# A change to a kernel

A Trainium2 kernel in raw Bass. Each change is traced through the code before it is run; then its result is given, and at the end why.

## The inputs

The reference program's inputs, by name, type and shape:

~~~text
x: float32 [50000, 64]
src: int32 [25000]
dst: int32 [25000]
edge_attr_2: float32 [25000, 2]
edge_attr_3: float32 [25000, 3]
L0_gnn_W1: float32 [25, 64, 64]
L0_gnn_root1: float32 [64, 64]
L0_gnn_bias1: float32 [64]
L0_gnn_W2: float32 [25, 64, 64]
L0_gnn_root2: float32 [64, 64]
L0_gnn_bias2: float32 [64]
L1_gnn_Wd1: float32 [3, 64]
L1_gnn_bd1: float32 [64]
L1_gnn_g1: float32 [64]
L1_gnn_b1: float32 [64]
L1_gnn_Wd2: float32 [64, 64]
L1_gnn_bd2: float32 [64]
L1_gnn_g2: float32 [64]
L1_gnn_b2: float32 [64]
L1_gnn_W1: float32 [64, 64]
L1_gnn_W2: float32 [64, 64]
L1_gnn_W3: float32 [64, 64]
~~~

## The kernel

This version passes the check below. Parts that the changes do not touch are left out, as marked.

~~~python
from contextlib import ExitStack
import concourse.bass as bass
from concourse import mybir
F32 = mybir.dt.float32
BF16 = mybir.dt.bfloat16
I32 = mybir.dt.int32
ALU = mybir.AluOpType
ACT = mybir.ActivationFunctionType
AX = mybir.AxisListType.X
P = 128
C = 64
K = 5
TPG = 4
EG = TPG * P
NPP = 8
NG = P * NPP
KC = 3
KO = K * C
# ... lines 19 to 21 left out
EPS = 1e-5
class Group:
# ... lines 24 to 32 left out
    def times(self, per, plus=0):
        if self.h is None:
            return per * self.off + plus
        return self.h * (2 * per) + (per * self.off + plus)
    def uses(self, per):
        if self.h is None:
            return per * (self.off // 2 + 1)
        return self.h * per + per * (self.off // 2 + 1)
    def within(self, n):
        return self.h is not None or 0 <= self.off < n
# ... lines 43 to 51 stand in the diff
def wait_fill(eng, sems, g, per):
    value = g.uses(per)
    if not isinstance(value, int) or value > 0:
        eng.wait_ge(sems[g.parity], value)
def build(nc, a, out):
    E = a["src"].shape[0]
    N = a["x"].shape[0]
    EGROUPS = -(-E // EG)
    NGROUPS = -(-N // NG)
# ... lines 61 to 66 stand in the diff
    FULL1 = E // P - P
    REST = E % P
    with ExitStack() as ctx:
        def sb(name, shape, dt=F32):
            return ctx.enter_context(nc.sbuf_tensor(name, shape, dt))
        def sem(name):
            return ctx.enter_context(nc.semaphore(name))
        def pair(name):
# ... lines 75 to 80 stand in the diff
        T1n = T1.rearrange("(n two) c -> n (two c)", two=2)
        T2n = T2.rearrange("(n two) c -> n (two c)", two=2)
        ident = sb("ident", [P, P])
        zero = sb("zero", [P, C])
# ... lines 85 to 93 stand in the diff
        dstI = sb("dstI", [P, TILES], I32)
        halfI = sb("halfI", [P, TILES], I32)
# ... lines 96 to 103 stand in the diff
            def __init__(self, start=0):
                self.at = start
            def take(self, shape, dt=F32):
                n = 1
                for d in shape[1:]:
                    n *= d
                words = n // 2 if dt == BF16 else n
                v = arena[0:shape[0], self.at:self.at + words]
                self.at += words
                assert self.at <= ARENA
                if dt != F32:
                    v = v.bitcast(dt)
                if len(shape) == 2:
                    return v
                if len(shape) == 3:
                    return v.rearrange("p (a b) -> p a b", a=shape[1])
                return v.rearrange("p (a b c) -> p a b c", a=shape[1], b=shape[2])
        first = Arena()
        rows_i = first.take([P, 4, 2 * P], I32)
        rows_f = first.take([P, 4, 2 * P])
        rows_r = first.take([P, 2 * P], BF16)
        ends_r = first.take([P, 2 * P])
        begins_r = first.take([P, 2 * P])
        ea2 = first.take([P, 2, P * 2])
        ea3 = first.take([P, 2, P * 3])
# ... lines 129 to 135 stand in the diff
        srow = [sb(f"srow{i}", [P, TPG, C]) for i in (0, 1)]
        lnc = sb("lnc", [P, 2 * TPG, C])
        lnq = sb("lnq", [P, 2 * TPG, C])
        lns = sb("lns", [P, 8, 2 * TPG])
        a0r = sb("a0r", [P, TPG, K])
# ... lines 141 to 152 stand in the diff
        agg = [conv_mem.take([C, EG]) for _ in (0, 1)]
        att_mem = Arena()
        x1 = [att_mem.take([P, 2 * TPG, C]) for _ in (0, 1)]
        xn = att_mem.take([P, TPG, 2 * C])
        pp, d0, lm, dm = (att_mem.take([P, EG]) for _ in range(4))
# ... lines 158 to 164 stand in the diff
            cols = slice(b * P, b * P + width)
            for q, t in ((0, srcI), (1, dstI), (2, outI), (3, halfI)):
                turns.append((rows_f[:, q, b * P:b * P + P], t[:, cols]))
            for c in (0, 1):
                turns.append((ea2[:, b, :].rearrange("t (p c) -> t c p", c=2)[:, c], vcol[:, c, cols]))
            for c in (0, 1, 2):
                turns.append((ea3[:, b, :].rearrange("t (p c) -> t c p", c=3)[:, c], E3x[:, cols, c]))
# ... lines 172 to 178 stand in the diff
        s_w = sem("weights_loaded")
        s_id = sem("ident_built")
        s_prep = sem("rows_prepared")
# ... lines 182 to 215 stand in the diff
            return {
                "gathered": pair(f"c{n}_gathered"), "scattered": pair(f"c{n}_scattered"),
                "gidx": steps(f"c{n}_gidx", "copy"), "sidx": steps(f"c{n}_sidx", "copy"),
                "front": steps(f"c{n}_front", front), "froot": steps(f"c{n}_froot", "root"),
                "pe": steps(f"c{n}_pe", "t0 t1 m0 t2 m1 t3 m2 m3"),
# ... lines 221 to 223 left out
                "at": steps(f"c{n}_at", "at"), "row": steps(f"c{n}_row", "row"),
# ... lines 225 to 227 left out
                "n2": steps(f"c{n}_n2", "out" if n == 1 else "acc out"),
            }
        cs = {1: conv_sems(1), 2: conv_sems(2)}
        at = {
            "gathered": pair("a_gathered"), "scattered": pair("a_scattered"),
# ... lines 233 to 239 stand in the diff
            "fin": steps("a_fin", "rec y out"),
        }
        def scatter_done(eng, s):
            for par in (0, 1):
                eng.wait_ge(s["scattered"][par], 16 * TPG * ((G + 1 - par) // 2))
        def node_stores_done(eng, s, per):
            for par in (0, 1):
                eng.wait_ge(s["nstore"][par], per * ((G + 1 - par) // 2))
        @block.sync
        def _(sp):
            sp.wait_ge(s_mem, 7)
# ... lines 251 to 277 left out
            sp.dma_start(restart_d[0:P * P].rearrange("(t p) -> t p", p=P), rows_r[:, 0:P]).then_inc(s_rst, 16)
            sp.dma_start(restart_d[P * P:TILES * P].rearrange("(t p) -> t p", p=P),
                         rows_r[0:ROWS1, P:2 * P]).then_inc(s_rst, 16)
# ... lines 281 to 286 stand in the diff
                             zero[0:ZP, :].unsqueeze(1).broadcast_to([ZP, N // ZP, C])).then_inc(s_zero, 16)
            def node_rows(view, g):
# ... lines 289 to 295 stand in the diff
                    n = g + 1
                    wait(sp, s["n1"], n - 2, "cen")
# ... lines 298 to 331 left out
        def _(pool):
            pool.memset(ident[:, :], 0.0).then_inc(s_id, 1)
            pool.wait_ge(s_id, 1)
            pool.affine_select(out=ident[:, :], in_=ident[:, :], compare_op=ALU.not_equal, fill=1.0, base=0,
                               pattern=[[-1, P]], channel_multiplier=1).then_inc(s_id, 1)
# ... lines 337 to 352 left out
            def conv(s, table, width, target, read):
                def step(g):
                    if (g + 2).within(G):
                        n = g + 2
                        wait(pool, s["gidx"], n, "copy")
                        wait(pool, s["front"], n - 2, read)
                        pool.sem_inc(pool_gate, 1)
                        gather(n, s, table, width, 1)
                    if (g - 1).within(G):
                        n = g - 1
                        if n.h is None and n.off == 0:
                            pool.wait_ge(s_zero, 32)
                        wait(pool, s["sidx"], n, "copy")
                        wait(pool, s["row"], n, "row")
                        pool.sem_inc(pool_gate, 1)
                        scatter(n, s, target, half_bound)
# ... lines 369 to 375 left out
            def step(g):
                if (g + 2).within(G):
                    n = g + 2
                    wait(pool, at["gidx"], n, "dst")
                    wait(pool, at["ln"], n - 2, "adds")
                    pool.sem_inc(pool_gate, 1)
                    gather(n, at, T2n, 2 * C, 2)
                if (g - 2).within(G):
                    n = g - 2
                    wait(pool, at["sidx"], n, "copy")
                    wait(pool, at["fin"], n, "out")
                    pool.sem_inc(pool_gate, 1)
                    scatter(n, at, out, out_bound)
# ... lines 389 to 391 left out
        def _(act):
            act.wait_ge(s_mem, 7)
            for i in (0, 1):
                W = a[f"L0_gnn_W{i + 1}"]
                for k0 in range(K):
                    lo = C * (k0 % 2)
                    act.dma_start(Wk[i][lo:lo + C, k0 // 2],
                                  W.rearrange("(k1 k0) i o -> k0 i k1 o", k0=K)[k0]).then_inc(s_w, 16)
                for q in (0, 1):
                    act.dma_start(root[i][C * q:C * q + C, C * q:C * q + C], a[f"L0_gnn_root{i + 1}"])\
# ... lines 402 to 450 stand in the diff
                    if (g + 2).within(G):
                        e = g + 2
                        wait_fill(act, s["gathered"], e - 2, 16 * TPG)
                        act.activation(gidx[e.parity][:, 0:TPG], tiles_of(srcI, e), ACT.Copy)\
                            .then_inc(s["gidx"].sem, 1)
                    if (g - 1).within(G):
                        e = g - 1
                        wait_fill(act, s["scattered"], e - 2, 16 * TPG)
                        act.activation(sidx[e.parity][:, :], tiles_of(halfI, e), ACT.Copy)\
                            .then_inc(s["sidx"].sem, 1)
                    if n == 1 and (g + 1).within(G):
                        wait(act, s["front"], g + 1, "eps")
                        act.activation(lns[:, 3, 0:TPG], lns[:, 2, 0:TPG], ACT.Sqrt).then_inc(s["froot"].sem, 1)
                    if n == 1 and g.within(G):
                        wait(act, s["n1"], g, "eps")
                        act.activation(nst[:, 3, :], nst[:, 2, :], ACT.Sqrt).then_inc(s["nroot"].sem, 1)
                    if g.within(G):
                        for j in range(TPG):
                            wait(act, s["pe"], g, f"t{j}")
                            act.activation(ZT[j % 2][:, :, :], bank[j % 2][:, 0:KC * P], ACT.Relu)\
                                .then_inc(s["zt"].sem, 1)
                    if (g - 1).within(G):
                        e = g - 1
                        wait(act, s["at"], e, "at")
                        act.activation(srow[e.parity][:, :, :], bank[5][:, 0:TPG * C], ACT.Copy)\
                            .then_inc(s["row"].sem, 1)
                    if g.within(G):
                        wait(act, s["npe"], g, "nt")
                        act.activation(nhT[:, :], bank[6][:, :], ACT.Relu).then_inc(s["nact"].sem, 1)
# ... lines 480 to 482 left out
            def step(g):
                if (g + 2).within(G):
                    e = g + 2
                    wait_fill(act, at["gathered"], e - 2, 32 * TPG)
                    for k, t in ((0, srcI), (1, dstI)):
                        act.activation(gidx[e.parity][:, k * TPG:(k + 1) * TPG], tiles_of(t, e), ACT.Copy)\
                            .then_inc(at["gidx"].sem, 1)
                if (g - 1).within(G):
                    e = g - 1
                    wait_fill(act, at["scattered"], e - 2, 16 * TPG)
# ... lines 493 to 501 stand in the diff
                    wait(act, at["s2"], g - 1, "scan")
                    act.activation(pp[:, :], lm[:, :], ACT.Exp).then_inc(at["exp"].sem, 1)
                    wait(act, at["s1"], g, "cut")
                    act.activation(d0[:, :], dm[:, :], ACT.Exp).then_inc(at["exp"].sem, 1)
            each(act, step, 2, 1)
        @block.tensor
        def _(pe):
            pe.wait_ge(s_id, 2)
            pe.wait_ge(s_prep, PREP)
            for n, (v, _) in enumerate(turns):
                if n >= 8:
                    pe.wait_ge(s_col, n - 7)
                pe.transpose(bank[n % 8][:, 0:P], v, ident[:, :]).then_inc(s_tr, 1)
# ... lines 515 to 547 stand in the diff
                    wait(pe, s["front"], g, f"z{j}")
                    if j < 2:
# ... lines 550 to 552 left out
                    for c in range(KC):
                        tr = pe.transpose(bank[j % 2][:, c * P:c * P + P], Z[g.parity][:, j, c * P:c * P + P],
                                          ident[:, :])
                    tr.then_inc(s["pe"].sem, 1)
                def product(g, j):
# ... lines 558 to 562 left out
                    for c in range(KC):
                        mm = pe.matmul(bank[2 + j % 2][:, 0:KO], ZT[j % 2][:, c, :],
                                       Wk[n - 1][:, c].rearrange("p k o -> p (k o)"),
                                       start=(c == 0), stop=(c == KC - 1))
                    mm.then_inc(s["pe"].sem, 1)
                def step(g):
# ... lines 569 to 577 left out
                    if (g - 1).within(G):
                        e = g - 1
                        wait(pe, s["scan"], e, "agg")
                        wait(pe, s["row"], e - 1, "row")
                        pe.sem_inc(pe_gate, 1)
                        for j in range(TPG):
                            tr = pe.transpose(bank[5][:, j * C:j * C + C], agg[e.parity][:, j * P:j * P + P],
                                              ident[0:C, 0:C])
                        tr.then_inc(s["at"].sem, 1)
                    if g.within(G):
# ... lines 588 to 590 left out
                        for q in range(4):
                            tr = pe.transpose(bank[6][:, q * P:q * P + P],
                                              nh[:, 2 * q:2 * q + 2, :].rearrange("p t c -> p (t c)"), ident[:, :])
                        tr.then_inc(s["npe"].sem, 1)
                        wait(pe, s["nact"], g, "nts")
                        wait(pe, s["n2"], g - 1, "out" if n == 1 else "acc")
                        for q in range(4):
                            mm = pe.matmul(bank[7][:, q * P:q * P + P], nhT[:, q * P:q * P + P], root[n - 1][:, :],
                                           start=True, stop=True)
                        mm.then_inc(s["npe"].sem, 1)
                        wait(pe, s["comb"], g, "msg")
                        wait(pe, s["scan"], g - 1, "agg")
                        pe.sem_inc(pe_gate, 1)
                        for j in range(TPG):
                            tr = pe.transpose(bank[4][0:C, j * P:j * P + P], msg[:, j, :], ident[:, :])
                        tr.then_inc(s["mt"].sem, 1)
# ... lines 607 to 613 stand in the diff
                    wait(pe, at["s2"], e, "scan")
                    wait(pe, at["fin"], e - 2, "y")
                    for j in range(TPG):
                        tr = pe.transpose(bank[6 + e.parity][:, j * P:j * P + P], sums[e.parity][:, j * P:j * P + P],
                                          ident[:, :])
                    tr.then_inc(at["rt"].sem, 1)
                if (g + 1).within(G):
                    e = g + 1
                    wait(pe, at["ln"], e, "xn")
                    wait(pe, at["xts"], e - 2, "xts")
                    pe.sem_inc(pe_gate, 1)
                    for j in range(TPG):
                        tr = pe.transpose(bank[e.parity][:, j * P:j * P + P],
                                          xn[:, j], ident[:, :])
                    tr.then_inc(at["xt"].sem, 1)
                if g.within(G):
                    wait(pe, at["xts"], g, "xts")
                    for b, W, reader, name in ((2, Wqk, "s1", "lm"), (4, Wv, "s2", "pv")):
# ... lines 632 to 641 stand in the diff
        def _(dve):
            V_ = nc.vector
            V_.memset(rows_i[:, 0], 0).then_inc(s_mem, 1)
            V_.memset(rows_i[:, 1], int(SKIP)).then_inc(s_mem, 1)
            V_.memset(rows_i[:, 2:4], -1).then_inc(s_mem, 1)
# ... lines 647 to 656 stand in the diff
            def prep(ins):
                nonlocal n
# ... lines 659 to 661 left out
            dve.wait_ge(s_mem, 7)
# ... lines 663 to 674 left out
            for k, (_, dest) in enumerate(turns):
                dve.wait_ge(s_tr, k + 1)
                width = dest.shape[1]
                V_.tensor_copy(dest, bank[k % 8][:, 0:width]).then_inc(s_col, 1)
            n = len(turns)
            def col(ins):
                nonlocal n
                ins.then_inc(s_col, 1)
                n += 1
                dve.wait_ge(s_col, n)
            dve.wait_ge(s_col, n)
            for d, A in ((0, A0), (1, A1)):
                for k in range(K):
                    col(V_.tensor_scalar(hat[:, :], vcol[:, d, :], float(K - 1), -float(k), ALU.mult, ALU.add))
                    col(V_.tensor_scalar(hat2[:, :], hat[:, :], -1.0, 1.0, ALU.mult, ALU.add))
                    col(V_.scalar_tensor_tensor(out=hat[:, :], in0=hat[:, :], scalar=1.0, in1=hat2[:, :],
                                                op0=ALU.add, op1=ALU.min))
# ... lines 692 to 697 stand in the diff
                V_.tensor_scalar(st[:, 1, 0:n], st[:, 0, 0:n], -1.0 / C, None, ALU.mult).then_inc(s.sem, 1)
                wait(dve, s, g, "mean")
                V_.tensor_tensor(cbuf, src, st[:, 1, 0:n].unsqueeze(2).broadcast_to([P, n, C]), ALU.add)\
                    .then_inc(s.sem, 1)
                wait(dve, s, g, "cen")
                V_.tensor_tensor(qbuf, cbuf, cbuf, ALU.mult).then_inc(s.sem, 1)
                wait(dve, s, g, "sq")
                V_.tensor_reduce(st[:, 0, 0:n], qbuf, AX, ALU.add).then_inc(s.sem, 1)
                wait(dve, s, g, "var")
                V_.tensor_scalar(st[:, 2, 0:n], st[:, 0, 0:n], 1.0 / C, EPS, ALU.mult, ALU.add).then_inc(s.sem, 1)
            def root_of(g, s, roots, name, n, st):
# ... lines 709 to 740 stand in the diff
                f, c_, n1, n2 = s["front"], s["comb"], s["n1"], s["n2"]
                def front(g):
                    wait_fill(dve, s["gathered"], g, 16 * TPG)
                    c = lnc[:, 0:TPG, :]
# ... lines 745 to 756 left out
                    for j in range(TPG):
# ... lines 758 to 760 left out
                        V_.tensor_tensor(Z[g.parity][:, j, 0:KO].rearrange("p (k c) -> p k c", c=C),
                                         lnc[:, j:j + 1, :].broadcast_to([P, K, C]),
                                         w.unsqueeze(2).broadcast_to([P, K, C]), ALU.mult).then_inc(f.sem, 1)
                def scan(g):
                    wait(dve, s["mt"], g, "mt")
                    wait(dve, s["at"], g - 2, "at")
                    wait(dve, s["scan"], g - 1, "agg")
# ... lines 768 to 770 left out
                def combine(g):
                    for j in range(TPG):
                        wait(dve, s["pe"], g, f"m{j}")
                        V_.tensor_tensor(V[:, j].rearrange("p (k o) -> p k o", o=C), bank[2 + j % 2][:, 0:KO].rearrange("p (k o) -> p k o", o=C),
                                         A1[:, bass.ds(g.times(TPG, j), 1), :].rearrange("p t k -> p (t k)")
                                         .unsqueeze(2).broadcast_to([P, K, C]), ALU.mult).then_inc(c_.sem, 1)
# ... lines 777 to 792 left out
                def node_out(g):
# ... lines 794 to 797 left out
                    if n == 2:
                        V_.tensor_tensor(o, r, nx[g.parity][:, :, :], ALU.add).then_inc(n2.sem, 1)
# ... lines 800 to 803 left out
                def step(g):
                    if (g + 1).within(G):
                        front(g + 1)
                    if (g - 1).within(G):
                        node_out(g - 1)
                    if g.within(G):
                        node_in(g)
                    if (g - 1).within(G):
                        scan(g - 1)
                    if g.within(G):
                        combine(g)
                each(dve, step, 1, 1)
            conv(1)
# ... lines 817 to 823 stand in the diff
                X = x1[g.parity]
                wait(dve, fin, g - 2, "out")
                for slot, k, name in ((0, 1, "addd"), (1, 0, "adds")):
                    V_.tensor_tensor(X.rearrange("p (t e) c -> p t e c", e=2)[:, :, slot, :], gath[g.parity][:, :, k, 0:C], gath[g.parity][:, :, k, C:2 * C],
                                     ALU.add).then_inc(ln.sem, 1)
# ... lines 829 to 831 left out
                wait(dve, ln, g, "eps")
                v, y, t, u = (lns[:, k, :] for k in (2, 4, 5, 6))
                V_.tensor_scalar(t.bitcast(I32), v.bitcast(I32), 1, None, ALU.arith_shift_right).then_inc(ln.sem, 1)
                wait(dve, ln, g, "shift")
# ... lines 836 to 838 left out
                for i in range(3):
                    for c, args in (("a", (t, y, y, ALU.mult)), ("b", (u, t, v, ALU.mult)), ("c", None),
                                    ("d", (y, y, t, ALU.mult))):
                        wait(dve, ln, g, last)
                        if args is None:
                            V_.tensor_scalar(t, u, -0.5, 1.5, ALU.mult, ALU.add).then_inc(ln.sem, 1)
# ... lines 845 to 848 left out
                wait(dve, at["xt"], g - 1, "xt")
                V_.tensor_tensor(xn.rearrange("p t (e c) -> p (t e) c", e=2), lnc[:, :, :],
                                 y.unsqueeze(2).broadcast_to([P, 2 * TPG, C]), ALU.mult).then_inc(ln.sem, 1)
            def softmax(g):
                q1, q2 = bank[2 + g.parity], bank[4 + g.parity]
                mx, before = mb[g.parity], mb[1 - g.parity]
                wait(dve, s1, g - 1, "step")
                V_.tensor_copy(mx[:, 0:1], before[:, EG:EG + 1]).then_inc(s1.sem, 1)
# ... lines 857 to 863 left out
                V_.tensor_tensor(lm[:, :], q1[:, :], mx[:, 1:EG + 1], ALU.subtract).then_inc(s1.sem, 1)
                V_.tensor_tensor(dm[:, :], mx[:, 0:EG], mx[:, 1:EG + 1], ALU.subtract).then_inc(s1.sem, 1)
                wait(dve, s1, g, "step")
                V_.tensor_tensor(dm[:, :], dm[:, :], cut, ALU.add).then_inc(s1.sem, 1)
                wait(dve, at["exp"], g, "p")
                wait(dve, at["q"], g, "q2")
                V_.tensor_tensor(pp[C:P, :], pp[C:P, :], q2[C:P, :], ALU.mult).then_inc(s2.sem, 1)
# ... lines 871 to 885 left out
            def step(g):
                if (g - 1).within(G):
                    finish(g - 1)
                if (g + 1).within(G):
                    ends(g + 1)
                if g.within(G):
                    softmax(g)
# ... lines 893 to 912 left out
~~~

## The check

Each version is built for the chip and then run in the instruction-level simulator with its race detector on. The run must end, and the outputs must be finite and agree with the reference within bounds. A version can fail by a data race, a semaphore race, a deadlock, NaN or inf, wrong values, a read of memory that it has not written, or a refusal by the build. The simulator fills memory that was never written with NaN and refuses most reads of bytes that still belong to an earlier tile. The race detector takes semaphore waits and drains, with what follows from them, as order. Queue order serves between TensorE's matmuls and transposes, except in the row-tile case below; on another engine it does not order a compute instruction's write after an earlier compute instruction's read, whatever the distance. It also counts as data races, when nothing orders them, two engines on one PSUM bank and 32-partition quadrant, reads included; two matmuls from different row tiles of one tiling mode into one bank and quadrant; and two Pool instructions in which different Q7 cores both read or both write the same 16 partitions, the cores being counted from each operand's start partition. A wait on an engine's compute instruction covers its earlier compute instructions. Most reads of SBUF or PSUM bytes last written under another tensor's name are refused, padding included.

## Change 1, to the kernel above

~~~diff
--- before.py
+++ after.py
@@ -43,9 +43,12 @@
 class Steps:
     def __init__(self, sem, names):
         self.sem, self.names = sem, names.split()
-    def at(self, g, name):
+    def at(self, g, name=None):
+        if name is None:
+            assert len(self.names) == 1
+            name = self.names[0]
         return g.times(len(self.names), self.names.index(name) + 1)
-def wait(eng, steps, g, name):
+def wait(eng, steps, g, name=None):
     value = steps.at(g, name)
     if not isinstance(value, int) or value > 0:
         eng.wait_ge(steps.sem, value)
@@ -61,6 +64,8 @@
     assert EGROUPS == NGROUPS and EGROUPS % 2 == 1
     G = EGROUPS
     TILES = G * TPG
+    MT = 2 * TPG
+    MG = -(-TILES // MT)
     TAILP = (N - (NGROUPS - 1) * NG) // NPP
     assert TAILP * NPP == N - (NGROUPS - 1) * NG
     ROWS1 = TILES - P
@@ -75,6 +80,8 @@
             return [sem(name + "_even"), sem(name + "_odd")]
         def steps(name, names):
             return Steps(sem(name), names)
+        def signals(prefix, names):
+            return {n: steps(f"{prefix}_{n}", n) for n in names.split()}
         T1 = nc.dram_tensor("T1", (2 * N, C), F32, kind="Internal").ap()
         T2 = nc.dram_tensor("T2", (2 * N, C), F32, kind="Internal").ap()
         restart_d = nc.dram_tensor("restart_d", (TILES * P,), BF16, kind="Internal").ap()
@@ -85,9 +92,12 @@
         Wk = [sb(f"Wk{i}", [P, KC, K, C]) for i in (1, 2)]
         root = [sb(f"rootpair{i}", [P, P]) for i in (1, 2)]
         bias = [sb(f"bias{i}r", [P, C]) for i in (1, 2)]
-        Wd1 = sb("Wd1quad", [4 * TPG, TPG, C])
-        Wd2 = sb("Wd2pair", [P, P])
-        mrow = {n: sb(f"{n}r", [P, C]) for n in ("g1", "b1", "bd2", "g2", "b2")}
+        Wd1 = sb("Wd1blocks", [4 * MT, MT, C])
+        Wd2 = sb("Wd2blocks", [P, 2, C])
+        bd2 = sb("bd2r", [P, 1, C])
+        mcol = {n: sb(f"{n}c", [P, 1]) for n in ("g1", "b1", "g2", "b2")}
+        wsum = sb("wsum", [P, 2, MT])
+        spread = sb("spread", [P, 2, P])
         Wqk = sb("Wqk", [P, 2, C])
         Wv = sb("Wv", [P, 2, C])
         srcI = sb("srcI", [P, TILES], I32)
@@ -96,8 +106,8 @@
         outI = sb("outI", [P, TILES], I32)
         A0 = sb("A0", [P, TILES, K])
         A1 = sb("A1", [P, TILES, K])
-        E3x = sb("E3x", [P, TILES, 4])
-        D = sb("D", [P, TILES, C])
+        E3x = sb("E3x", [P, MG * MT, 4])
+        DT = sb("DT", [P, MG * MT // 2, P])
         restart = sb("restart", [P, TILES * P], BF16)
         arena = sb("arena", [P, ARENA])
         class Arena:
@@ -129,7 +139,9 @@
         vcol = first.take([P, 2, TILES])
         hat = first.take([P, TILES])
         hat2 = first.take([P, TILES])
-        e3s = sb("e3s", [P, TPG, 4])
+        mc = Arena().take([P, MG * MT, C])
+        mst = sb("mst", [P, 3, MG * MT])
+        e3s = [sb(f"e3s{i}", [P, MT * 4]) for i in (0, 1)]
         gath = [sb(f"gath{i}", [P, TPG, 2, 2 * C]) for i in (0, 1)]
         gidx = [sb(f"gidx{i}", [P, 2 * TPG], I32) for i in (0, 1)]
         sidx = [sb(f"sidx{i}", [P, TPG], I32) for i in (0, 1)]
@@ -141,12 +153,16 @@
         msg = sb("msg", [P, TPG, C])
         nhT = sb("nhT", [P, 4 * P])
         nst = sb("nst", [P, 4, NPP])
+        flat = [t.rearrange("p a b c -> p (a b c)") for t in gath]
+        mx = [t[:, 0:MT * C] for t in flat]
+        mg = [t[:, MT * C:2 * MT * C] for t in flat]
+        mq = [lnc, lnq]
+        e3T = [nhT[0:4 * MT, i * P:i * P + P] for i in (0, 1)]
         conv_mem = Arena()
         nx = [conv_mem.take([P, NPP, C]) for _ in (0, 1)]
         nt = [conv_mem.take([P, NPP, 2 * C]) for _ in (0, 1)]
         no = [conv_mem.take([P, NPP, C]) for _ in (0, 1)]
         nln, nq, nh = (conv_mem.take([P, NPP, C]) for _ in range(3))
-        assert conv_mem.at >= first.at
         V = conv_mem.take([P, TPG, K * C])
         ZT = [conv_mem.take([P, KC, P]) for _ in (0, 1)]
         Z = [conv_mem.take([P, TPG, KC * P]) for _ in (0, 1)]
@@ -158,7 +174,6 @@
         mb = [att_mem.take([P, EG + 1]) for _ in (0, 1)]
         sums = [att_mem.take([P, EG]) for _ in (0, 1)]
         rec = att_mem.take([P, TPG, C])
-        DD = [att_mem.take([P, TPG, 2 * C]) for _ in (0, 1)]
         XT = [att_mem.take([P, EG]) for _ in (0, 1)]
         turns = []
         for b, width in ((0, P), (1, ROWS1)):
@@ -172,7 +187,7 @@
         PREP = 7
         COLS = len(turns) + 2 * K * 4
         ROW_LOADS = 16 * 19
-        WEIGHTS = 16 * (2 * (K + 3) + 2 * TPG + 8 + len(mrow))
+        WEIGHTS = 16 * (2 * (K + 3) + 2 * MT + 8 + 1 + 2 * len(mcol))
         bank = [ctx.enter_context(nc.psum_tensor(f"bank{i}", [P, 512], F32)) for i in range(8)]
         s_mem = sem("memsets")
         s_rows = sem("rows_loaded")
@@ -182,34 +197,30 @@
         s_tr = sem("rows_turned")
         s_col = sem("columns_stored")
         s_neg = sem("W2_negated")
+        s_wc = sem("weights_centred")
         s_rst = sem("restarts_written")
         s_rsb = sem("restarts_spread")
         s_zero = sem("halves_zeroed")
         pool_gate, pe_gate, sp_gate = sem("pool_gate"), sem("pe_gate"), sem("sp_gate")
         block = ctx.enter_context(nc.Block())
-        def each(eng, step, before, after):
+        def each(eng, step, before, after, n=G, ahead=2):
             first = 3
-            pairs = (G - 1 - 2 - first + 1) // 2
+            pairs = (n - ahead - first) // 2
             for g in range(-before, first):
                 step(Group(None, g))
             with eng.Fori(0, pairs) as h:
                 step(Group(h, first))
                 step(Group(h, first + 1))
-            for g in range(first + 2 * pairs, G + after):
+            for g in range(first + 2 * pairs, n + after):
                 step(Group(None, g))
         def tiles_of(t, g):
             return t[:, bass.ds(g.times(TPG), TPG)]
-        m = {
-            "act": steps("mlp1_act", "copy turned root"),
-            "pe": steps("mlp1_pe", "turn product"),
-            "dve": steps("mlp1_dve", "sum mean cen sq var eps rstd norm scale shift"),
-        }
-        m2 = {
-            "act": steps("mlp2_act", "copy turned root"),
-            "pe": steps("mlp2_pe", "turn product"),
-            "dve": steps("mlp2_dve", "bias sum mean cen sq var eps rstd norm scale shift"),
-        }
-        s_gelu = sem("gelu_done")
+        m1 = signals("mlp1", "copy turn turned product square keep var")
+        m2 = signals("mlp2", "norm turn gelu product keep square var")
+        m3 = signals("mlp3", "norm turn gelu")
+        s_mvar, s_mroot = sem("mlp_variances"), sem("mlp_roots")
+        def end_of(eng, steps_, n=G):
+            eng.wait_ge(steps_.sem, n * len(steps_.names))
         def conv_sems(n):
             front = "sum mean cen sq var eps rstd a0r z0 z1 z2 z3" if n == 1 else "h z0 z1 z2 z3"
             node = "sum mean cen sq var eps rstd xn" if n == 1 else "xn"
@@ -233,7 +244,7 @@
             "gidx": steps("a_gidx", "src dst"), "sidx": steps("a_sidx", "copy"),
             "ln": steps("a_ln", "addd adds sum mean cen sq var eps shift seed "
                         + " ".join(f"n{i}{c}" for i in range(3) for c in "abcd") + " xn"),
-            "xt": steps("a_xt", "xt"), "xts": steps("a_xts", "dd xts"),
+            "xt": steps("a_xt", "xt"), "xts": steps("a_xts", "xts"),
             "q": steps("a_q", "q1 q2"),
             "s1": steps("a_s1", "carry max lm step cut"), "exp": steps("a_exp", "p d0"),
             "s2": steps("a_s2", "pv scan"), "rt": steps("a_rt", "rt"),
@@ -281,6 +292,7 @@
             sp.wait_ge(s_rst, 32)
             sp.dma_start(restart[:, :], restart_d.rearrange("(a e) -> a e", a=1).broadcast_to([P, TILES * P]))\
                 .then_inc(s_rsb, 16)
+            sp.wait_ge(s_w, WEIGHTS)
             ZP = 80
             for T in (T1, T2):
                 sp.dma_start(T.rearrange("(p r two) c -> two p r c", p=ZP, two=2)[1],
@@ -289,7 +301,7 @@
                 if g.h is None and g.off == NGROUPS - 1:
                     return view[(NGROUPS - 1) * NG:N].rearrange("(p j) c -> p j c", j=NPP), TAILP
                 return view[bass.ds(g.times(NG), NG)].rearrange("(p j) c -> p j c", j=NPP), P
-            sp.wait_ge(s_col, COLS)
+            end_of(sp, m3["norm"], MG)
             s = cs[1]
             def step1(g):
                 if (g + 1).within(G):
@@ -402,49 +414,64 @@
                         .then_inc(s_w, 16)
                 act.dma_start(bias[i][:, :], a[f"L0_gnn_bias{i + 1}"].rearrange("(a c) -> a c", a=1)
                               .broadcast_to([P, C])).then_inc(s_w, 16)
-            for j in range(TPG):
+            for j in range(MT):
                 act.dma_start(Wd1[4 * j:4 * j + 3, j, :], a["L1_gnn_Wd1"]).then_inc(s_w, 16)
                 act.dma_start(Wd1[4 * j + 3:4 * j + 4, j, :], a["L1_gnn_bd1"].rearrange("(a c) -> a c", a=1))\
                     .then_inc(s_w, 16)
             for q in (0, 1):
-                act.dma_start(Wd2[C * q:C * q + C, C * q:C * q + C], a["L1_gnn_Wd2"]).then_inc(s_w, 16)
+                act.dma_start(Wd2[C * q:C * q + C, q, :], a["L1_gnn_Wd2"]).then_inc(s_w, 16)
                 act.dma_start(Wqk[0:C, q, :], a["L1_gnn_W1"]).then_inc(s_w, 16)
                 act.dma_start(Wqk[C:P, q, :], a["L1_gnn_W2"]).then_inc(s_w, 16)
                 act.dma_start(Wv[C:P, q, :], a["L1_gnn_W3"]).then_inc(s_w, 16)
-            for n, t in mrow.items():
-                act.dma_start(t[:, :], a[f"L1_gnn_{n}"].rearrange("(a c) -> a c", a=1).broadcast_to([P, C]))\
-                    .then_inc(s_w, 16)
+                for n, t in mcol.items():
+                    act.dma_start(t[C * q:C * q + C, :], a[f"L1_gnn_{n}"].rearrange("(c a) -> c a", a=1))\
+                        .then_inc(s_w, 16)
+            act.dma_start(bd2[:, 0, :], a["L1_gnn_bd2"].rearrange("(a c) -> a c", a=1).broadcast_to([P, C]))\
+                .then_inc(s_w, 16)
             act.wait_ge(s_w, WEIGHTS)
             nc.scalar.mul(Wqk[C:P, :, :], Wqk[C:P, :, :], -1.0).then_inc(s_neg, 1)
             act.wait_ge(s_col, COLS)
             def step(g):
-                if g.within(G):
-                    wait(act, m["pe"], g - 1, "turn")
-                    act.activation(e3s[:, :, :], tiles_of(E3x, g), ACT.Copy).then_inc(m["act"].sem, 1)
-                    wait(act, m["pe"], g, "turn")
-                    act.activation(nhT[0:16, 0:P], bank[0][0:16, 0:P], ACT.Copy).then_inc(m["act"].sem, 1)
-                    wait(act, m["dve"], g, "eps")
-                    act.activation(lns[:, 3, 0:TPG], lns[:, 2, 0:TPG], ACT.Sqrt).then_inc(m["act"].sem, 1)
-            each(act, step, 0, 0)
-            GP = 4
-            act.wait_ge(m["dve"].sem, G * len(m["dve"].names))
-            for q in range(GP):
-                part = D[:, q * TILES // GP:(q + 1) * TILES // GP, :]
-                act.activation(part, part, ACT.Gelu).then_inc(s_gelu, 1)
-            act.wait_ge(s_gelu, GP)
-            def step(g):
-                if g.within(G):
-                    wait(act, m2["pe"], g - 1, "turn")
-                    act.activation(msg[:, :, :], tiles_of(D, g), ACT.Copy).then_inc(m2["act"].sem, 1)
-                    wait(act, m2["pe"], g, "turn")
-                    act.activation(nhT[:, 0:2 * P], bank[0][:, 0:2 * P], ACT.Copy).then_inc(m2["act"].sem, 1)
-                    wait(act, m2["dve"], g, "eps")
-                    act.activation(lns[:, 3, 0:TPG], lns[:, 2, 0:TPG], ACT.Sqrt).then_inc(m2["act"].sem, 1)
-            each(act, step, 0, 0)
-            act.wait_ge(m2["dve"].sem, G * len(m2["dve"].names))
-            for q in range(GP):
-                part = D[:, q * TILES // GP:(q + 1) * TILES // GP, :]
-                act.activation(part, part, ACT.Gelu).then_inc(s_gelu, 1)
+                if (g + 2).within(MG):
+                    e = g + 2
+                    wait(act, m1["turn"], e - 2)
+                    act.activation(e3s[e.parity][:, :].rearrange("p (t c) -> p t c", c=4),
+                                   E3x[:, bass.ds(e.times(MT), MT), :], ACT.Copy).then_inc(m1["copy"].sem, 1)
+                if (g + 1).within(MG):
+                    e = g + 1
+                    wait(act, m1["turn"], e)
+                    wait(act, m1["product"], e - 2)
+                    act.activation(e3T[e.parity], bank[e.parity][0:4 * MT, 0:P], ACT.Copy)\
+                        .then_inc(m1["turned"].sem, 1)
+                if g.within(MG):
+                    wait(act, m1["keep"], g)
+                    wait(act, m1["var"], g - 2)
+                    act.activation(mq[g.parity][:, :, :], mc[:, bass.ds(g.times(MT), MT), :], ACT.Square)\
+                        .then_inc(m1["square"].sem, 1)
+            each(act, step, 2, 0, MG)
+            act.wait_ge(s_mvar, 1)
+            act.activation(mst[:, 2, :], mst[:, 1, :], ACT.Sqrt).then_inc(s_mroot, 1)
+            def step(g):
+                if (g + 1).within(MG):
+                    e = g + 1
+                    wait(act, m2["turn"], e)
+                    wait(act, m2["product"], e - 2)
+                    act.activation(mg[e.parity], bank[e.parity][:, :], ACT.Gelu, scale=mcol["g1"][:, :],
+                                   bias=mcol["b1"][:, :]).then_inc(m2["gelu"].sem, 1)
+                if g.within(MG):
+                    wait(act, m2["keep"], g)
+                    wait(act, m2["var"], g - 2)
+                    act.activation(mq[g.parity][:, :, :], mc[:, bass.ds(g.times(MT), MT), :], ACT.Square)\
+                        .then_inc(m2["square"].sem, 1)
+            each(act, step, 1, 0, MG)
+            act.wait_ge(s_mvar, 2)
+            act.activation(mst[:, 2, :], mst[:, 1, :], ACT.Sqrt).then_inc(s_mroot, 1)
+            def step(g):
+                wait(act, m3["turn"], g)
+                act.activation(DT[:, bass.ds(g.times(MT // 2), MT // 2), :],
+                               bank[4 + g.parity][:, :].rearrange("p (t e) -> p t e", e=P), ACT.Gelu,
+                               scale=mcol["g2"][:, :], bias=mcol["b2"][:, :]).then_inc(m3["gelu"].sem, 1)
+            each(act, step, 0, 0, MG)
             def conv(n):
                 s = cs[n]
                 def step(g):
@@ -493,9 +520,6 @@
                     act.activation(sidx[e.parity][:, :], tiles_of(outI, e), ACT.Copy).then_inc(at["sidx"].sem, 1)
                 if g.within(G):
                     wait(act, at["q"], g - 2, "q2")
-                    act.activation(DD[g.parity].rearrange("p t (h c) -> p t h c", h=2),
-                                   tiles_of(D, g).unsqueeze(2).broadcast_to([P, TPG, 2, C]), ACT.Copy)\
-                        .then_inc(at["xts"].sem, 1)
                     wait(act, at["xt"], g, "xt")
                     act.activation(XT[g.parity][:, :], bank[g.parity][:, :], ACT.Relu).then_inc(at["xts"].sem, 1)
                     wait(act, at["s1"], g, "lm")
@@ -515,33 +539,41 @@
             pe.wait_ge(s_w, WEIGHTS)
             pe.wait_ge(s_neg, 1)
             pe.wait_ge(s_col, COLS)
-            def step(g):
-                if g.within(G):
-                    wait(pe, m["act"], g, "copy")
+            pe.wait_ge(s_wc, 9)
+            def step(g):
+                if (g + 1).within(MG):
+                    e = g + 1
+                    wait(pe, m1["copy"], e)
+                    wait(pe, m1["turned"], e - 2)
                     pe.sem_inc(pe_gate, 1)
-                    pe.transpose(bank[0][0:16, 0:P], e3s[:, :, :].rearrange("p t c -> p (t c)"), ident[:, :])\
-                        .then_inc(m["pe"].sem, 1)
-                    wait(pe, m["act"], g, "turned")
-                    wait(pe, m["dve"], g - 1, "cen")
+                    pe.transpose(bank[e.parity][0:4 * MT, 0:P], e3s[e.parity][:, :], ident[:, :])\
+                        .then_inc(m1["turn"].sem, 1)
+                if g.within(MG):
+                    wait(pe, m1["turned"], g)
+                    wait(pe, m1["keep"], g - 2)
                     pe.sem_inc(pe_gate, 1)
-                    pe.matmul(bank[2][:, 0:TPG * C], nhT[0:16, 0:P], Wd1[:, :, :].rearrange("k t c -> k (t c)"),
-                              start=True, stop=True).then_inc(m["pe"].sem, 1)
-            each(pe, step, 0, 0)
-            pe.wait_ge(s_gelu, 4)
-            def step(g):
-                if g.within(G):
-                    wait(pe, m2["act"], g, "copy")
-                    for q in (0, 1):
-                        tr = pe.transpose(bank[0][:, q * P:q * P + P],
-                                          msg[:, 2 * q:2 * q + 2, :].rearrange("p t c -> p (t c)"), ident[:, :])
-                    tr.then_inc(m2["pe"].sem, 1)
-                    wait(pe, m2["act"], g, "turned")
-                    wait(pe, m2["dve"], g - 1, "bias")
-                    for q in (0, 1):
-                        mm = pe.matmul(bank[2][:, q * P:q * P + P], nhT[:, q * P:q * P + P], Wd2[:, :],
-                                       start=True, stop=True)
-                    mm.then_inc(m2["pe"].sem, 1)
-            each(pe, step, 0, 0)
+                    pe.matmul(bank[2 + g.parity][:, :], e3T[g.parity], Wd1[:, :, :].rearrange("k t c -> k (t c)"),
+                              start=True, stop=True).then_inc(m1["product"].sem, 1)
+            each(pe, step, 1, 0, MG)
+            def turn_chunk(g, s, b):
+                wait(pe, s["norm"], g)
+                wait(pe, s["gelu"], g - 2)
+                for q in range(MT // 2):
+                    tr = pe.transpose(bank[b + g.parity][:, q * P:q * P + P], mx[g.parity][:, q * P:q * P + P],
+                                      ident[:, :])
+                tr.then_inc(s["turn"].sem, 1)
+            def step(g):
+                if (g + 1).within(MG):
+                    turn_chunk(g + 1, m2, 0)
+                if g.within(MG):
+                    wait(pe, m2["gelu"], g)
+                    wait(pe, m2["keep"], g - 2)
+                    for q in range(MT // 2):
+                        mm = pe.matmul(bank[2 + g.parity][:, q * P:q * P + P], mg[g.parity][:, q * P:q * P + P],
+                                       Wd2[:, :, :].rearrange("k t c -> k (t c)"), start=True, stop=True)
+                    mm.then_inc(m2["product"].sem, 1)
+            each(pe, step, 1, 0, MG)
+            each(pe, lambda g: turn_chunk(g, m3, 4), 0, 0, MG)
             def conv(n):
                 s = cs[n]
                 def turn_z(g, j):
@@ -607,7 +639,6 @@
                 each(pe, step, 0, 1)
             conv(1)
             conv(2)
-            pe.wait_ge(s_gelu, 8)
             def step(g):
                 if (g - 1).within(G):
                     e = g - 1
@@ -632,10 +663,10 @@
                         wait(pe, at[reader], g - 2, name)
                         pe.matmul(bank[b + g.parity][:, :], W[:, :, :].rearrange("p t c -> p (t c)"),
                                   XT[g.parity][:, :], start=True, stop=False, skip_group_check=True)
-                        for j in range(TPG):
-                            mm = pe.matmul(bank[b + g.parity][:, j * P:j * P + P],
-                                           DD[g.parity][:, j], ident[:, :],
-                                           start=False, stop=(j == TPG - 1), skip_group_check=True)
+                        for j in (0, 1):
+                            mm = pe.matmul(bank[b + g.parity].rearrange("p (t h e) -> p h t e", h=2, e=P)[:, j],
+                                           spread[:, j, :], DT[:, bass.ds(g.times(TPG // 2), TPG // 2), :],
+                                           start=False, stop=(j == 1), skip_group_check=True)
                         mm.then_inc(at["q"].sem, 1)
             each(pe, step, 1, 1)
         @block.vector
@@ -647,10 +678,8 @@
             V_.memset(ea2[:, :, :], 0.0).then_inc(s_mem, 1)
             V_.memset(ea3[:, :, :], 0.0).then_inc(s_mem, 1)
             for t in (Wk[0][C:P, KC - 1], Wk[1][C:P, KC - 1], root[0][:, :], root[1][:, :],
-                      Wd1[:, :, :], Wd2[:, :], Wv[:, :, :], agg[1]):
+                      Wd1[:, :, :], Wd2[:, :, :], Wv[:, :, :], spread[:, :, :]):
                 V_.memset(t, 0.0)
-            V_.memset(Z[0][:, :, KO:KC * P], 0.0)
-            V_.memset(Z[1][:, :, KO:KC * P], 0.0)
             V_.memset(E3x[:, :, :], 1.0).then_inc(s_mem, 1)
             V_.memset(zero[:, :], 0.0).then_inc(s_mem, 1)
             n = 0
@@ -692,6 +721,22 @@
                     col(V_.tensor_scalar(A[:, :, k], hat[:, :], 0.0, None, ALU.max))
             assert n == COLS
             dve.wait_ge(s_w, WEIGHTS)
+            n = 0
+            for w, p, b in ((Wd1, 4 * MT, MT), (Wd2, P, 2), (bd2, P, 1)):
+                total, mean = wsum[0:p, 0, 0:b], wsum[0:p, 1, 0:b]
+                V_.tensor_reduce(total, w[:, :, :], AX, ALU.add).then_inc(s_wc, 1)
+                dve.wait_ge(s_wc, n + 1)
+                V_.tensor_scalar(mean, total, -1.0 / C, None, ALU.mult).then_inc(s_wc, 1)
+                dve.wait_ge(s_wc, n + 2)
+                V_.tensor_tensor(w[:, :, :], w[:, :, :], mean.unsqueeze(2).broadcast_to([p, b, C]), ALU.add)\
+                    .then_inc(s_wc, 1)
+                n += 3
+                dve.wait_ge(s_wc, n)
+            dve.wait_ge(s_id, 2)
+            for q in (0, 1):
+                half = slice(q * C, q * C + C)
+                V_.tensor_copy(spread[half, q, :].rearrange("p (h c) -> p h c", h=2),
+                               ident[half, half].unsqueeze(1).broadcast_to([C, 2, C]))
             def centre(g, s, src, n, cbuf, qbuf, st):
                 V_.tensor_reduce(st[:, 0, 0:n], src, AX, ALU.add).then_inc(s.sem, 1)
                 wait(dve, s, g, "sum")
@@ -709,32 +754,52 @@
                 wait(dve, roots, g, name)
                 V_.reciprocal(st[:, 1, 0:n], st[:, 3, 0:n]).then_inc(s.sem, 1)
                 wait(dve, s, g, "rstd")
-            def row4(t):
-                return t[:, :].unsqueeze(1).broadcast_to([P, TPG, C])
-            def mlp(s, src_of, bias_row, scale_row, shift_row):
-                def step(g):
-                    if not g.within(G):
-                        return
-                    wait(dve, s["pe"], g, "product")
-                    src = bank[2][:, 0:TPG * C].rearrange("p (t c) -> p t c", c=C)
-                    d = s["dve"]
-                    if bias_row is not None:
-                        V_.tensor_tensor(lnc[:, TPG:, :], src, row4(bias_row), ALU.add).then_inc(d.sem, 1)
-                        wait(dve, d, g, "bias")
-                        src = lnc[:, TPG:, :]
-                    c = lnc[:, 0:TPG, :]
-                    centre(g, d, src, TPG, c, lnq[:, 0:TPG, :], lns)
-                    root_of(g, d, s["act"], "root", TPG, lns)
-                    V_.tensor_tensor(c, c, lns[:, 1, 0:TPG].unsqueeze(2).broadcast_to([P, TPG, C]), ALU.mult)\
-                        .then_inc(d.sem, 1)
-                    wait(dve, d, g, "norm")
-                    V_.tensor_tensor(c, c, row4(scale_row), ALU.mult).then_inc(d.sem, 1)
-                    wait(dve, d, g, "scale")
-                    V_.tensor_tensor(tiles_of(D, g), c, row4(shift_row), ALU.add).then_inc(d.sem, 1)
-                each(dve, step, 0, 0)
-            mlp(m, None, None, mrow["g1"], mrow["b1"])
-            dve.wait_ge(s_gelu, 4)
-            mlp(m2, None, mrow["bd2"], mrow["g2"], mrow["b2"])
+            def chunk_of(t, g):
+                return t[:, bass.ds(g.times(MT), MT), :]
+            def as_chunk(t):
+                return t.rearrange("p (t c) -> p t c", c=C)
+            def var(g, s):
+                wait(dve, s["square"], g)
+                V_.tensor_reduce(mst[:, 0, bass.ds(g.times(MT), MT)], mq[g.parity][:, :, :], AX, ALU.add)\
+                    .then_inc(s["var"].sem, 1)
+            def roots(s, n):
+                end_of(dve, s["var"], MG)
+                V_.tensor_scalar(mst[:, 1, :], mst[:, 0, :], 1.0 / C, EPS, ALU.mult, ALU.add).then_inc(s_mvar, 1)
+                dve.wait_ge(s_mroot, n)
+                V_.reciprocal(mst[:, 1, :], mst[:, 2, :]).then_inc(s_mem, 1)
+                dve.wait_ge(s_mem, 7 + n)
+            def norm(g, s):
+                wait(dve, s["turn"], g - 2)
+                V_.tensor_tensor(as_chunk(mx[g.parity]), chunk_of(mc, g),
+                                 mst[:, 1, bass.ds(g.times(MT), MT)].unsqueeze(2).broadcast_to([P, MT, C]),
+                                 ALU.mult).then_inc(s["norm"].sem, 1)
+            def step(g):
+                if g.within(MG):
+                    wait(dve, m1["product"], g)
+                    V_.tensor_copy(chunk_of(mc, g), as_chunk(bank[2 + g.parity][:, :]))\
+                        .then_inc(m1["keep"].sem, 1)
+                if (g - 1).within(MG):
+                    var(g - 1, m1)
+            dve.wait_ge(s_rst, 32)
+            each(dve, step, 0, 1, MG)
+            roots(m1, 1)
+            def step(g):
+                if (g + 1).within(MG):
+                    norm(g + 1, m2)
+                if g.within(MG):
+                    wait(dve, m2["product"], g)
+                    V_.tensor_tensor(chunk_of(mc, g), as_chunk(bank[2 + g.parity][:, :]),
+                                     bd2[:, :, :].broadcast_to([P, MT, C]), ALU.add).then_inc(m2["keep"].sem, 1)
+                if (g - 1).within(MG):
+                    var(g - 1, m2)
+            each(dve, step, 1, 1, MG)
+            roots(m2, 2)
+            each(dve, lambda g: norm(g, m3), 0, 0, MG)
+            end_of(dve, m3["norm"], MG)
+            V_.memset(Z[0][:, :, KO:KC * P], 0.0)
+            V_.memset(Z[1][:, :, KO:KC * P], 0.0)
+            V_.memset(agg[1], 0.0).then_inc(s_mem, 1)
+            dve.wait_ge(s_mem, 10)
             dve.wait_ge(s_rsb, 16)
             def conv(n):
                 s = cs[n]
@@ -817,7 +882,7 @@
             conv(2)
             V_.memset(mb[1][:, EG:EG + 1], 0.0).then_inc(s_mem, 1)
             V_.memset(sums[1][:, EG - 1:EG], 0.0).then_inc(s_mem, 1)
-            dve.wait_ge(s_mem, 9)
+            dve.wait_ge(s_mem, 12)
             ln, s1, s2, fin = at["ln"], at["s1"], at["s2"], at["fin"]
             def ends(g):
                 wait_fill(dve, at["gathered"], g, 32 * TPG)
~~~

### Trace

**1. The hunks in order.**
- `Steps.at` and `wait`: the name becomes optional for one-name steps.
- `MT = 8`, `MG = ceil(TILES/8)`; `signals` builds one semaphore per name.
- Weights: `Wd1` [32,8,64], `Wd2` [P,2,64], `bd2`, `mcol`, `wsum`, `spread`.
- `E3x` grows to MG*MT tiles; `DT` replaces `D`.
- `mc` lies over the arena; `mst` and two `e3s` are added; `mx`/`mg` lie on `gath`, `mq` on `lnc`/`lnq`, `e3T` on `nhT`. An assert and `DD` go, so `XT` moves.
- Semaphores `s_wc`, `m1`, `m2`, `m3`, `s_mvar`, `s_mroot`; `each` takes `n`.
- SP: waits for `s_w` and for the last m3 norm.
- ACT, PE, DVE: three pipelined loops replace the two MLP passes; the `Z`/`agg[1]` memsets move.
- Attention: `spread` x `DT` replaces `DD` x `ident`; the last `s_mem` wait becomes 12.

**2. Counts.** Weight DMAs: 2*(K+3); 2*MT in the `Wd1` loop; 8 in the q loop; 4 `mcol` loads for each of two q; one `bd2`. This is the new `WEIGHTS`. `s_mem`: three `rows_i`, `ea2`, `ea3`, `E3x`, `zero` make 7; the reciprocals make 8 and 9 (`7 + n`), `agg[1]` 10, `mb` and `sums` 12. All are DVE's, and each later one follows a wait, so no wait can be met by different increments.

**3. Loop bounds.** `pairs = (n - 2 - 3)//2` equals the old `(G - 5)//2` for n=G. For n=20: pairs 7, looped g 3..16, static 17 onward. The largest looped `g+2` is 18, inside 20. For odd n=17: pairs 6, looped 3..14, `g+2`=16, the last one. The parity of `first` and `first + 1` alternates as before.

**4. Weight centring.** Does subtracting each block's row mean reproduce the layer-norm mean? Wd1 row 4j+i is nonzero only in block j, and zero blocks have mean 0. The bd1 row and bd2 are centred too, so every product has zero mean over C. DVE waits `s_w`, and each of the nine steps waits `s_wc`; PE waits 9. `wsum` reuse sits behind those waits.

**5. m1 by hand.** ACT g=-2: `copy(0)`. g=-1: `copy(1)`, then `turned(0)` waits turn 0. PE g=-1: `turn(0)` waits copy 0 and writes bank 0 rows 0..31. PE g=0: turn 1 into bank 1, product 0 into bank 2 after turned 0. DVE g=0: keep 0. ACT g=0: copy 2 (turn 0), turned 1, square 0 (keep 0). Middle, g=7: turn 8 waits turned 6, so bank 0 is free; product 7 waits keep 5, bank 3; turned 8 waits product 6, so e3T[0] is free; square 7 waits var 5. Each wait names an item issued earlier or unblocked by one: no cycle. Last: the final chunk's extra four tiles of `E3x` hold the 1.0 memset, so they are written and finite.

**6. What does mc overwrite?** Its first keep lands on `rows_i` and the other early rows. DVE waited for all `s_tr` and `s_col`, which ends the PE reads of `ea2`, `ea3`, `rows_f` and DVE's own `hat` work. SP's DMAs still read `rows_r`; `dve.wait_ge(s_rst, 32)` closes that, 32 being both DMAs' full counts. Those DMAs precede SP's new `s_w` wait, so no cycle forms.

**7. Variance.** `roots` waits MG var increments, then `mst[:,1]`, ACT's `mst[:,2]`, reciprocal back to row 1, and a wait on `s_mem`. In the second pass row 1 is overwritten after the norm reads: var was waited for and follows every m2 norm on DVE, so the wait covers them. Row 2's earlier reader was waited through `s_mem`.

**8. m2.** DVE norm g+1 waits turn g-1 (mx slot). PE turn g+1 waits gelu g-1 (bank 0/1). ACT gelu g+1 waits product g-1 (mg slot). Product g waits keep g-2 (bank 2/3). Keep g overwrites `mc` chunk g after norm g's read: product g implies gelu g, turn g, norm g. The m1 square read of that chunk ended before `s_mvar` reached 1. Layout: partition is (t%2)*64+c after the turn, matching `mcol` doubled on both halves and block-diagonal `Wd2`; the output is [edge, (t,o)]. The four `start=True` products in one bank do not accumulate, so cleared bits do no harm (the Trainium skill's PSUM page says bits, not data, are cleared).

**9. m3.** norm 0 and 1 write `mx` without a wait; their PE readers in m2 precede the products whose keeps DVE awaited. Turns go to banks 4/5, gelu g-2 guards them. `DT` slices of four at 4g, up to MG*4, fit. The Trainium skill's ScalarE page allows [128,1] pointer scale and bias.

**10. Hand-over to conv.** SP loads `nx` after all m3 norms, so no `mc` reader remains. DVE waits the same, then clears `Z` and `agg[1]`, and waits 10; the padding of `Z` and `agg[1]` is thus written after `mc` ends. Gathers into `gath` wait `gidx`, which ACT writes after every m3 gelu, hence after every turn that read `mx` and every product that read `mg`. `lnc` as `mq`: its var reads were awaited. `nhT`: PE's m1 reads are long awaited. PE's first writes of banks 0 and 4 follow DVE fronts that depend on those gathers.

**11. Attention.** `spread[64j+c, j, m]` is 1 for m mod 64 = c, from `ident` after `s_id` 2; its memset is under `s_mem` 7. `DT` pairs 2g, 2g+1 hold tiles 4g..4g+3; half j selects tile 2t+j, and the output view `[:, j]` covers columns 256t+128j+e. Shapes agree, [128,2,128] on both. The opening `start=True` product covers all 512 columns, so both adds accumulate. PE sees `spread` through m1 keeps and `DT` through later ACT waits, so the removed `s_gelu` wait leaves nothing open.

**12. Moved XT.** att_mem before `XT`: 1024+512+2048+1026+1024+256 = 5890 words, so `XT` spans 5890..6914 over `V` (5632..6912) and two words of `ZT`. ACT writes it after `xt`, which follows DVE's `xn`, itself after conv(2). The old readers are done. `xts` now has one name, and its waits count by `Steps`.

**13. Space.** `ARENA` is left out. `mc` needs MG*MT*64 words and `take` asserts it; conv_mem's visible parts need 11776 words, which would hold 184 tiles. The total cannot be formed. Outside the arena growth is small: Wd1, spread, DT's tail and mst against the dropped rows.

**14. Weighing.** No printed line gives a fault. The riskiest access is `mc` over the arena, closed on entry by `s_rst` 32 and on exit by `end_of(..., m3["norm"], MG)` on SP and DVE. The remaining doubt is the unseen arena size. The forecast is a pass.

Verdict before the run: it passes the check (chance of passing: 80 in 100).

### Result

The version passed the check.

## Why change 1 passed

A near version failed with a data race:

~~~text
PsumBankConflict: PSUM bank conflict (core 0): Activation READ(bank2) and the earlier DVE READ(bank2) both use PSUM bank 2, partitions 0-31, and nothing orders them: the earlier instruction is DVE instruction #92 and engine Activation is only synchronized with DVE instructions through #89.
Prior Instruction I-3470 : DVE TensorCopy wait:S[mlp1_product]>=1 out=[dt.float32@arena_set:[[12800, 128], [1, 512]]] in=[dt.float32@bank2_set:[[512, 128], [1, 512]]]  update:S[mlp1_keep]++1
[cut]
~~~

From that version to this one:

~~~diff
--- before.py
+++ after.py
@@ -445,8 +445,8 @@
                         .then_inc(m1["turned"].sem, 1)
                 if g.within(MG):
-                    wait(act, m1["product"], g)
+                    wait(act, m1["keep"], g)
                     wait(act, m1["var"], g - 2)
-                    act.activation(mq[g.parity].rearrange("p t c -> p (t c)"), bank[2 + g.parity][:, :],
-                                   ACT.Square).then_inc(m1["square"].sem, 1)
+                    act.activation(mq[g.parity][:, :, :], mc[:, bass.ds(g.times(MT), MT), :], ACT.Square)\
+                        .then_inc(m1["square"].sem, 1)
             each(act, step, 2, 0, MG)
             act.wait_ge(s_mvar, 1)
@@ -552,5 +552,4 @@
                     wait(pe, m1["turned"], g)
                     wait(pe, m1["keep"], g - 2)
-                    wait(pe, m1["square"], g - 2)
                     pe.sem_inc(pe_gate, 1)
                     pe.matmul(bank[2 + g.parity][:, :], e3T[g.parity], Wd1[:, :, :].rearrange("k t c -> k (t c)"),
@@ -782,4 +781,5 @@
                 if (g - 1).within(MG):
                     var(g - 1, m1)
+            dve.wait_ge(s_rst, 32)
             each(dve, step, 0, 1, MG)
             roots(m1, 1)
~~~

The place most likely to break is the first MLP pass, where a product in `bank[2 + g.parity]` is needed twice, by DVE for the centred rows and by ACT for the squares. In this version only DVE reads that bank, with `V_.tensor_copy(chunk_of(mc, g), as_chunk(bank[2 + g.parity][:, :]))`. ACT runs `wait(act, m1["keep"], g)` and squares `mc[:, bass.ds(g.times(MT), MT), :]`, which is SBUF. PE then reuses the bank after `wait(pe, m1["keep"], g - 2)`, which covers its one reader.

In the near version ACT waited for `m1["product"]`, and for `m1["var"]` of two groups back, and read `bank[2 + g.parity]` itself. The message names the pair: an Activation read of bank2 and DVE instruction #92, the I-3470 TensorCopy that waits `mlp1_product` and increments `mlp1_keep`. ACT was synchronized with DVE only through #89. The extra PE wait on `square` protected the later PE write and could not order the two readers.

The deciding rule is stated by the check and the message: two engines may not use one bank and 32-partition quadrant unordered, reads included. The Trainium skill's PSUM page agrees; it reports `PSUM_COLLISION` on trn2 for ScalarE-read with VectorE-read. This version on a chip: not run.

The trace in hindsight. The forecast was right. Step 5 decided it: it followed "square 0 (keep 0)" and saw that product 7 waits keep 5. The first wait puts the square after DVE's copy into `mc`, and the second holds bank 3 until its one reader is done. It did not state that the square's source is `mc` rather than the bank, nor raise reads by two engines as a hazard, so the main risk closed without being named. One detail of step 6 is false, without effect on the forecast: the first keep writes 512 words, all inside the 1024 words of `rows_i`, and `rows_r`, which starts at word 2048, is first reached by keep 4. The space doubt of step 13, which rested on the left-out `ARENA`, is settled by the pass; the near version's message shows a partition step of 12800 words for the arena, above the 11776 that step counted.

To carry over. When one matmul result in PSUM gains a second consumer on another engine, check that the two reads of the bank are ordered or that the second consumer reads an SBUF copy behind a wait on the copying engine; a wait on the producer orders neither reader against the other.
